# A change to a kernel

A Trainium2 kernel in raw Bass. Each change is traced through the code before it is run; then its result is given, and at the end why.

## The inputs

From the reference program:

~~~python
kernel_name = 'mk_flamingo_gated_d4_seqx_r8_97fbf6'
~~~

The reference program's inputs, by name, type and shape:

~~~text
x: float32 [2, 512, 128]
ctx_1024: float32 [2, 77, 128]
mask_1x1xSxS2_bk1: bool [1, 1, 512, 77]
mask_BxSx1_ik1: int32 [2, 512, 1]
g_xattn: float32 [4]
g_ffn: float32 [4]
L0_xattn_Wq: float32 [128, 128]
L0_xattn_Wk: float32 [128, 128]
L0_xattn_Wv: float32 [128, 128]
L0_xattn_Wp: float32 [128, 128]
L0_xattn_bp: float32 [128]
L0_xattn_lq1: float32 [4]
L0_xattn_lk1: float32 [4]
L0_xattn_lq2: float32 [4]
L0_xattn_lk2: float32 [4]
L0_xattn_subln_w: float32 [8]
L0_ffn_router_w: float32 [128, 8]
L0_ffn_w1: float32 [8, 128, 512]
L0_ffn_w2: float32 [8, 512, 128]
L1_xattn_Wq: float32 [128, 128]
L1_xattn_bq: float32 [128]
L1_xattn_Wk: float32 [128, 128]
L1_xattn_bk: float32 [128]
L1_xattn_Wv: float32 [128, 128]
L1_xattn_bv: float32 [128]
L1_xattn_Wo: float32 [128, 128]
L1_xattn_bo: float32 [128]
L1_ffn_W_r: float32 [128, 128]
L1_ffn_W_k: float32 [128, 128]
L1_ffn_W_v: float32 [128, 128]
L1_ffn_mu_r: float32 [128]
L1_ffn_mu_k: float32 [128]
L2_xattn_Wq: float32 [128, 128]
L2_xattn_bq: float32 [128]
L2_xattn_Wk: float32 [128, 128]
L2_xattn_bk: float32 [128]
L2_xattn_Wv: float32 [128, 128]
L2_xattn_bv: float32 [128]
L2_xattn_Wo: float32 [128, 128]
L2_xattn_bo: float32 [128]
L2_ffn_router_w: float32 [8, 128]
L2_ffn_router_bias: float32 [8]
L2_ffn_sw1: float32 [128, 256]
L2_ffn_sw3: float32 [128, 256]
L2_ffn_sw2: float32 [256, 128]
L2_ffn_ew1: float32 [8, 128, 128]
L2_ffn_ew2: float32 [8, 128, 128]
L3_xattn_Wq: float32 [128, 128]
L3_xattn_bq: float32 [128]
L3_xattn_Wk: float32 [128, 128]
L3_xattn_bk: float32 [128]
L3_xattn_Wv: float32 [128, 128]
L3_xattn_bv: float32 [128]
L3_xattn_Wo: float32 [128, 128]
L3_xattn_bo: float32 [128]
L3_ffn_mosa_router_w: float32 [128, 8]
L3_ffn_mosa_wqkv: float32 [128, 8, 192]
L3_ffn_mosa_wo: float32 [512, 128]
L3_ffn_dense_wqkv: float32 [128, 8, 192]
L3_ffn_dense_wo: float32 [512, 128]
~~~

## The kernel

This version passes the check below. Parts that the changes do not touch are left out, as marked.

~~~python
from contextlib import ExitStack
import numpy as np
import concourse.bass as bass
from concourse import mybir
F32 = mybir.dt.float32
I32 = mybir.dt.int32
U8 = mybir.dt.uint8
ALU = mybir.AluOpType
ACT = mybir.ActivationFunctionType
AX = mybir.AxisListType
D = 128
B = 2
T = 512
N = B * T
NT = N // 128
TB = T // 128
SK = 77
# ... lines 18 to 25 left out
        dict(layer=2, nsub=2, nh=8, scale=8 ** -0.5),
        dict(layer=3, nsub=2, nh=4, scale=128 ** -0.5)]
# ... lines 28 to 36 left out
WIDE0 = 32 * NG
def chunk0(g, c):
# ... lines 39 to 49 stand in the diff
SEL = T // 8
# ... lines 51 to 58 stand in the diff
NS = len(TURNS) * PAIRS
def tiles_done(n):
    r, i = divmod(n, len(TURNS))
    return TB * r + (1, 2, 4)[i]
RING = [("pair", 0), ("turn", 0), ("pair", 1)]
# ... lines 64 to 67 left out
def ring_banks(kind, n):
    at = 2 * (RING.index((kind, n)) % 2)
# ... lines 70 to 93 left out
BANK7 = [("tokens", 1)] + [f for n in sorted(FILL) for f in FILL[n] if f] + [("spread", 7)]
def fill(n, k):
    return FILL.get(n, (None, None, None))[k]
TURNED_BANK = [None, (4, 5, 7, 5, 7)]
# ... lines 98 to 103 stand in the diff
    return dict(wide=1, keys=1, k_placed=1, values=B, v_placed=B)
def copied(a, u, j):
# ... lines 106 to 115 left out
def columns(*widths):
    at, out = 0, {}
# ... lines 118 to 128 left out
COLS = columns(("g", 8), ("lq1", 4), ("lk1", 4), ("lq2", 4), ("lk2", 4), ("subln", 1), ("bp", 1),
# ... lines 130 to 132 left out
def constants():
# ... lines 134 to 178 left out
    place = 512.0 + np.arange(T)[:, None]
# ... lines 180 to 182 left out
def build(nc, A, out):
    with ExitStack() as ctx:
        sems = {}
        def S(name):
            if name not in sems:
                sems[name] = ctx.enter_context(nc.semaphore(name))
            return sems[name]
        def sb(name, shape, dt=F32):
            return ctx.enter_context(nc.sbuf_tensor(name, shape, dt))
        PS = ctx.enter_context(nc.psum_tensor("PS", [128, 8, 512], F32))
# ... lines 193 to 198 left out
        ctxf = ctxr[:].rearrange("p b k -> p (b k)")
        wa = sb("wa", [128, 4, 4, 128])
        wa0, wa1, wa2, wa3 = (wa[:, n] for n in range(4))
        wqk0 = sb("wqk0", [128, 2, 4 * WIDE0])
        wf1 = sb("wf1", [128, 3, 128])
# ... lines 204 to 218 left out
        mask3f = sb("mask3", [128, N])
        mask3 = mask3f[:].bitcast(I32)
        def C(name, p=128):
            lo, hi = CONST[name]
            return cst[0:p, lo:hi]
# ... lines 224 to 226 left out
        def V(name, p=128, j=None):
            lo, hi = COLS[name]
            return cols[0:p, lo:hi] if j is None else cols[0:p, lo + j:lo + j + 1]
        def R(name):
# ... lines 231 to 236 stand in the diff
        h = [hp[:, b, 1:T + 1] for b in range(B)]
        tg = sb("tg", [128, 8])
        small = sb("small", [128, 16])
# ... lines 240 to 263 left out
        OT = sb("OT", [128, B, 2, T])
        G = OT[:].rearrange("p b z t -> p b (z t)")
        qf = OT[:, 0]
        den = sb("den", [128, 4, T])
# ... lines 268 to 270 left out
        att = sb("att", [128, B, T])
        rms = sb("rms", [128, B, 64])
        rmsr = sb("rmsr", [128, B, TB, 16])
        yb = sb("yb", [128, B, T])
# ... lines 275 to 281 left out
        r8t = sb("r8t", [128, 10, 8])
# ... lines 283 to 285 left out
        GC = [[OT[:, b, n, :] for n in range(2)] for b in range(B)]
        destb = sq[:].rearrange("p b t -> p (b t)")
        gateb = xc[:].rearrange("p b t -> p (b t)")
# ... lines 289 to 297 left out
        QK = [wmoe[:, r * 2 * T:(r + 1) * 2 * T].rearrange("p (j t) -> p j t", j=2) for r in range(2)]
# ... lines 299 to 368 left out
        def arrived(eng, *names):
            for n in sorted({lot[name] for name in names}):
                eng.wait_ge(S(f"loaded_{n}"), 16 * len(loads[n]))
# ... lines 372 to 378 left out
        xb = [x[:, b * T:(b + 1) * T] for b in range(B)]
        @block.tensor
        def _(pe):
            def mm(o, l, r, start=True, stop=True):
                return nc.tensor.matmul(o, l, r, start=start, stop=stop, skip_group_check=True)
            def keep_clock(bank, *widths):
                for w in widths:
                    mm(PS[:, bank, 0:w], ident, cst[:, 0:w])
            def ln_centre(i, b):
                if i > 0:
                    pe.wait_ge(S(f"x_ready_{b}"), i)
# ... lines 390 to 395 stand in the diff
            def layernorm(i):
                for part in (ln_centre, ln_variance):
# ... lines 398 to 419 left out
            def attention0():
                def query(u, bank):
                    s = u % 4
                    mm(PS[0:WIDE0, bank, :], wqk0[:, 0, s * WIDE0:(s + 1) * WIDE0], h[u // 4]).then_inc(S("st_query"), 1)
# ... lines 424 to 461 left out
                def turn(b):
                    pe.wait_ge(S("l0_rms_done"), b + 1)
                    for t in range(TB):
                        last = nc.tensor.transpose(PS[:, 7, t * 128:(t + 1) * 128], ot0[:, b, t, 0:128], ident)
# ... lines 466 to 471 stand in the diff
                for b in range(B):
                    ln_variance(0, b)
                arrived(pe, "ctx", "wa0")
                pe.wait_ge(S("l0_widened"), 4)
# ... lines 476 to 481 stand in the diff
                        c0, m = chunk0(0, c)
                        last = mm(PS[0:m, 6, (2 * b + c) * 128:(2 * b + c) * 128 + 128], ctxr[:, b, c0:c0 + m], wa0[:, 2, :])
# ... lines 484 to 487 left out
                pe.wait_ge(S("ln_h_1"), 1)
# ... lines 489 to 505 left out
                for u in range(NU):
# ... lines 507 to 527 left out
                    if u > 0:
                        if u + 1 < NU:
                            pe.wait_ge(S("st_added"), u + 2)
                        else:
                            pe.wait_ge(S("st_y_placed"), 1)
# ... lines 533 to 537 left out
                ln_centre(1, 0)
                keep_clock(2, 512)
# ... lines 540 to 549 stand in the diff
            def scores2(u, tiles):
# ... lines 551 to 564 left out
            def attention(a, i, w):
# ... lines 566 to 603 left out
                def turn(b):
                    pe.wait_ge(s_("o_taken"), nsub * (b + 1))
                    if b == 1:
                        pe.wait_ge(s_("y_placed"), 1)
                    for t in range(TB):
                        last = nc.tensor.transpose(PS[:, 7, t * 128:(t + 1) * 128], OT[:, b, 0, t * 128:(t + 1) * 128],
                                                   ident)
# ... lines 611 to 616 stand in the diff
                    yield lambda: project(b)
# ... lines 618 to 621 left out
                for u in range(len(units)):
# ... lines 623 to 637 left out
                    if units[u][0] == 1 and u + 1 < len(units):
# ... lines 639 to 648 stand in the diff
                    if s == 0:
                        pe.wait_ge(S(f"ln_h_{b}"), 7)
                    mm(PS[:, bank, :], WIDE[2][:, 0, s * 128:(s + 1) * 128], h[b]).then_inc(S("st_query"), 1)
                def scores(u, half):
                    b, s = divmod(u, 2)
                    pe.wait_ge(S("st_q_placed"), FIRST["q_placed"] + u + 1)
                    if u or half:
                        pe.wait_ge(S("st_max"), FIRST["max"] + 2 * u + half)
# ... lines 657 to 678 left out
                def weigh(u):
                    b, s = divmod(u, 2)
                    pe.wait_ge(S("st_exps"), FIRST["exps"] + 2 * u + 2)
                    if u:
                        pe.wait_ge(S("st_taken"), FIRST["taken"] + u)
# ... lines 684 to 686 left out
                def turn_sums(u):
                    pe.wait_ge(S("st_o_placed"), FIRST["o_placed"] + u + 1)
                    for t in range(TB):
                        last = nc.tensor.transpose(PS[:, SUM_BANK, t * 128:(t + 1) * 128], oT3[:, t * 128:(t + 1) * 128], ident)
                    last.then_inc(S("st_turned_sums"), 1)
                def turn(b):
                    pe.wait_ge(S("st_taken"), FIRST["taken"] + 2 * (b + 1))
# ... lines 694 to 714 stand in the diff
                query(3, SUM_BANK)
# ... lines 716 to 747 stand in the diff
                    for t in range(TB):
                        n = b * TB + t
                        nc.tensor.transpose(PS[:, 4 + b, t * 128:(t + 1) * 128], h[b][:, t * 128:(t + 1) * 128], ident)
# ... lines 751 to 756 stand in the diff
                pe.wait_ge(S("moe_prefix"), 1)
                mm(PS[:, 7, 0:64], C("tri"), rt[:, 3, :], stop=False)
                mm(PS[:, 7, 0:64], C("ones"), rt[:, 4, :], start=False).then_inc(S("moe_cum"), 1)
                arrived(pe, "rows", "wa1")
# ... lines 761 to 784 left out
                last.then_inc(S("moe_slots"), 1)
                for t in range(NT):
                    last = nc.tensor.transpose(PS[:, 6 + t // 4, (t % 4) * 128:(t % 4) * 128 + 128],
                                               r8t[:, 6, t:t + 1].to_broadcast([128, 128]), ident)
# ... lines 789 to 794 stand in the diff
                    if e >= 2:
# ... lines 796 to 820 left out
            def between():
                def lin_query(b):
                    pe.wait_ge(S(f"ln_h_{b}"), 3)
                    mm(PS[:, 4 + 2 * b, :], wa1[:, 0, :], h[b]).then_inc(S("between"), 1)
# ... lines 825 to 829 left out
                def lin_project(b):
                    pe.wait_ge(S("lin_att"), b + 1)
                    mm(PS[:, 4 + 2 * b, :], wa1[:, 3, :], att[:, b, :]).then_inc(S("between"), 1)
                def mixed(b, n, bank):
                    pe.wait_ge(S("wmix"), 4)
                    pe.wait_ge(S(f"ln_h_{b}"), 4)
                    mm(PS[:, bank, :], wmix[:, 2 * n, :], h[b], stop=False)
                    mm(PS[:, bank, :], wmix[:, 2 * n + 1, :], hp[:, b, 0:T], start=False).then_inc(S("between"), 1)
# ... lines 838 to 843 stand in the diff
                combine(2, 1)
                ln_variance(2, 0)
                combine(3, 1)
                combine(4, 1)
# ... lines 848 to 875 stand in the diff
                mix_values(1, 4)
                scores2(0, (2, 3))
                ln_centre(4, 1)
                ln_variance(4, 1)
                query2(1, 0, 4)
                query2(1, 1, 5)
            def experts():
# ... lines 883 to 894 left out
                def downs(n):
# ... lines 896 to 899 left out
                        return
# ... lines 901 to 906 stand in the diff
                        pe.wait_ge(S("ex_summed"), n - 7)
# ... lines 908 to 911 left out
                def logits(b):
                    for t in range(TB):
                        n = b * TB + t
# ... lines 915 to 921 stand in the diff
                pe.wait_ge(S("ln_h_1"), 6)
# ... lines 923 to 932 left out
            def final_layer():
                arrived(pe, "const3", "wd")
                def prepare(r):
                    b, p = divmod(r, 4)
                    at = ring_banks("pair", r).start
# ... lines 938 to 943 left out
                def tokens(b):
# ... lines 945 to 957 left out
                def scores(n):
# ... lines 959 to 965 left out
                    at, to = ring_banks("turn", n).start, 0
# ... lines 967 to 972 left out
                def turn(n):
                    pe.wait_ge(S("d_exps"), 2 * tiles_done(n))
                    if n == 0:
                        pe.wait_ge(S("ln_h_1"), 8)
                        pe.wait_ge(S("sp_work"), 2)
                    else:
                        pe.wait_ge(S("d_turned"), n)
                    blocks = sum(t + 1 for t in TURNS[n % 3])
                    for z in range(2):
                        for c in range(blocks):
                            last = nc.tensor.transpose(PS[:, 4 + z, c * 128:(c + 1) * 128],
                                                       PR[n % 3][:, z, c * 128:(c + 1) * 128], ident)
                    last.then_inc(S("d_groups"), 1)
# ... lines 986 to 1093 left out
                def filler(f):
# ... lines 1095 to 1100 left out
                    elif kind == "spread":
                        spread(n)
                    else:
# ... lines 1104 to 1118 stand in the diff
                pe.wait_ge(S("sp_htok"), 1)
                values(0, 6)
# ... lines 1121 to 1124 left out
                pe.wait_ge(S("ln_h_1"), 8)
# ... lines 1126 to 1155 left out
        def _(act):
            A_ = nc.scalar.activation
# ... lines 1158 to 1164 stand in the diff
                A_(xc[:, b, :], xc[:, b, :], ACT.Exp, scale=-0.5).then_inc(S(f"ln_rstd_{b}"), 1)
            def norm(i, b):
                ln_squares(i, b)
                ln_root(i, b)
# ... lines 1169 to 1173 left out
            def bias(name, s):
                at = COLS[name][0] - COLS["bq2"][0] + s
# ... lines 1176 to 1194 left out
            def attention(a, i):
# ... lines 1196 to 1200 left out
                def project(b):
                    act.wait_ge(s_("projected"), b + 1)
                    A_(yb[:, b, :], PS[:, 7, :], ACT.Identity, bias=small[:, 11 + a:12 + a]).then_inc(s_("y_placed"), 1)
# ... lines 1204 to 1212 left out
                for u, (b, s) in enumerate(units):
# ... lines 1214 to 1224 left out
                    if s == nsub - 1:
                        todo += [nothing]
                        todo += [lambda b=b: project(b)]
# ... lines 1228 to 1233 stand in the diff
                def place(u, bank):
                    act.wait_ge(S("st_query"), FIRST["query"] + u + 1)
                    A_(QA[:, u, :], PS[:, bank, :], ACT.Identity, bias=bias("bq3", u % 2)).then_inc(S("st_q_placed"), 1)
                def weights(u):
                    act.wait_ge(S("st_turned_scores"), FIRST["turned_scores"] + u + 1)
                    for g in (0, 2):
                        A_(PX[u % 2][0:SK, g:g + 2, :], PS[0:SK, KEY_BANKS[g]:KEY_BANKS[g] + 2, :], ACT.Exp,
                           scale=ATTN[2]["scale"]).then_inc(S("st_exps"), 1)
# ... lines 1242 to 1260 stand in the diff
                    nc.scalar.copy(QA0[:, u, :], PS[0:WIDE0, bank, :]).then_inc(S("st_q_placed"), 1)
                def weights(u, c):
                    for g in range(NG):
                        m = chunk0(g, c)[1]
                        act.wait_ge(S("st_turned_scores"), 6 * u + 3 * c + g + 1)
                        A_(P0[3 * c + g][0:m, :], PS[0:m, 3 + g, :], ACT.Exp, scale=0.5).then_inc(S("st_exps"), 1)
# ... lines 1267 to 1271 left out
                def project(b):
                    act.wait_ge(S("st_projected"), b + 1)
                    A_(yb[:, b, :], PS[:, 7, :], ACT.Identity, bias=V("bp")).then_inc(S("st_y_placed"), 1)
# ... lines 1275 to 1282 left out
                A_(small[:, 2:4], small[:, 0:2], ACT.Exp).then_inc(S("gates"), 1)
# ... lines 1284 to 1288 left out
                for u in range(4 * B):
# ... lines 1290 to 1295 left out
                    if u == 7:
                        project(0)
# ... lines 1298 to 1306 stand in the diff
                                   PS[:, 4 + b, :].rearrange("p (t f) -> p t f", t=TB)).then_inc(S("moe_htok"), 1)
                act.wait_ge(S("moe_diff"), 1)
                A_(rt[:, 2, :], rt[:, 1, :], ACT.Exp).then_inc(S("moe_exp"), 1)
# ... lines 1310 to 1312 left out
                A_(kf[:], PS[0:SK, 6, 0:256].rearrange("p (b f) -> p b f", b=B), ACT.Relu, scale=8 ** -0.5).then_inc(S("lin_kf"), 1)
# ... lines 1314 to 1317 left out
                act.wait_ge(S("moe_slots"), 1)
                for k in range(2):
                    nc.scalar.copy(destb[:, k * 512:(k + 1) * 512], PS[:, 4 + k, :]).then_inc(S("moe_bcopied"), 1)
                act.wait_ge(S("moe_slots"), 2)
                for k in range(2):
                    nc.scalar.copy(gateb[:, k * 512:(k + 1) * 512], PS[:, 6 + k, :]).then_inc(S("moe_bcopied"), 1)
                for e in range(E):
# ... lines 1325 to 1327 left out
                    A_(hid[:, e % 2, :], PS[:, 4 + e % 2, :], ACT.Gelu_apprx_tanh).then_inc(S("moe_gelu"), 1)
                act.preload_act_table_set(ROOTS)
            def between():
                def lin_shares(b):
                    act.wait_ge(S("between"), product("den", b))
                    link(A_(xc[:, b, :], PS[:, 2 * b + 1, :], ACT.Ln, bias=C("tiny")))
                    A_(xc[:, b, :], xc[:, b, :], ACT.Exp, scale=-1.0).then_inc(S("lin_rec"), 1)
                def lin_project(b):
                    act.wait_ge(S("between"), product("project", b))
                    A_(yb[:, b, :], PS[:, 4 + 2 * b, :], ACT.Identity, bias=V("bo1")).then_inc(S("lin_y"), 1)
                def mix_gate(b, bank):
                    act.wait_ge(S("between"), product("r", b))
# ... lines 1340 to 1359 stand in the diff
                mix_gate(1, 7)
# ... lines 1361 to 1364 left out
                ln_root(4, 1)
                weights2(0, 2)
                weights2(0, 3)
# ... lines 1368 to 1374 stand in the diff
                    act.wait_ge(S("ex_up"), n + 1)
# ... lines 1376 to 1382 left out
            def final_layer():
                def pair(r):
                    if r >= 2:
                        act.wait_ge(S("d_scores"), 2 * TB * (r - 1))
                    at = ring_banks("pair", r).start
# ... lines 1388 to 1394 left out
                def tokens(b):
# ... lines 1396 to 1401 left out
                def exps(n):
# ... lines 1403 to 1409 left out
                    for k, t in enumerate(TURNS[i]):
                        for z in range(2):
                            A_(PR[n % 3][:, z, to:to + (t + 1) * 128],
                               PS[:, ring_banks("turn", n).start + z, to:to + (t + 1) * 128], ACT.Exp,
                               bias=mxd[:, n % 2, k, z:z + 1],
# ... lines 1415 to 1426 left out
                def sparse(b, s):
# ... lines 1428 to 1439 left out
                    elif s == "swapped":
                        act.wait_ge(S("sp_product"), made(b, s))
                        A_(sps[:, 0, :], PS[64:128, 7, 0:8], ACT.Exp, scale=-1.0).then_inc(S("sp_gate"), 1)
                def soft(b):
                    act.wait_ge(S("sp_diff"), b + 1)
                    A_(spp, sdiff, ACT.Exp, scale=HP ** -0.5).then_inc(S("sp_p"), 1)
# ... lines 1446 to 1451 left out
                        sparse(*f)
# ... lines 1453 to 1461 stand in the diff
                values(0, 1, 6)
# ... lines 1463 to 1489 left out
        def _(dve):
            link = Chain(dve, "dve_own")
# ... lines 1492 to 1498 stand in the diff
            def residual(b, gate):
                v.scalar_tensor_tensor(xb[b], yb[:, b, :], tg[:, gate:gate + 1], xb[b], ALU.mult,
                                       ALU.add).then_inc(S(f"x_ready_{b}"), 1)
            def context(a):
# ... lines 1503 to 1505 left out
                if a == 2:
                    dve.wait_ge(S("l3_set"), 2)
# ... lines 1508 to 1514 left out
                for b in range(B):
                    dve.wait_ge(s_("values"), before(a, "values") + b + 1)
                    for z in range(2):
# ... lines 1518 to 1522 left out
                        at = (n % 4) * 128 + z * 64
# ... lines 1524 to 1540 left out
            def attention(a, i, layer):
# ... lines 1542 to 1556 left out
                def place(b):
                    dve.wait_ge(s_("turned"), b + 1)
                    v.tensor_copy(att[:, b, :], PS[:, 7, :]).then_inc(s_("att_done"), 1)
# ... lines 1560 to 1589 left out
            def attention3():
# ... lines 1591 to 1598 left out
                def add_max(u):
                    dve.wait_ge(S("st_max_turned"), FIRST["max_turned"] + u + 1)
                    v.tensor_tensor(QA[:, u, :], QA[:, u, :], PS[:, MAX_BANK, :], ALU.add).then_inc(S("st_added"), 1)
                def take(u):
                    b, z = divmod(u, 2)
                    dve.wait_ge(S("st_turned_sums"), FIRST["turned_sums"] + u + 1)
# ... lines 1605 to 1607 left out
                    v.tensor_tensor(dst.rearrange("p t (g f) -> p t g f", g=4), o[:, :, :, 0:16],
# ... lines 1609 to 1619 stand in the diff
                add_max(0)
                maxima(1, 0)
# ... lines 1622 to 1638 stand in the diff
                    for s in range(4):
                        at = (s % 2) * 154 + b * SK
# ... lines 1641 to 1645 left out
                def values():
                    dve.wait_ge(S("pool_set"), POOL_SET["first"])
                    vm = C("vmask0", CUT).rearrange("p (c f) -> p c f", c=2)
                    for b in range(B):
                        for c in range(2):
                            m = chunk0(0, c)[1]
                            at = (2 * b + c) * 128
# ... lines 1653 to 1699 left out
                def place(b):
                    dve.wait_ge(S("st_turned"), b + 1)
                    v.tensor_scalar(att[:, b, :], PS[:, 7, :], small[:, 5:6], None, ALU.mult).then_inc(S("st_att_done"), 1)
                def add(b):
                    dve.wait_ge(S("st_y_placed"), b + 1)
                    residual(b, 0)
# ... lines 1706 to 1711 stand in the diff
                    dve.wait_ge(S("gates"), 2)
                    link(v.tensor_tensor(small[:, 4:5], small[:, 3:4], small[:, 2:3], ALU.subtract))
                    link(v.tensor_scalar(small[:, 4:5], small[:, 4:5], -LAMBDA_INIT, None, ALU.add))
                    link(v.tensor_scalar(small[:, 5:6], V("subln"), 1.0 - LAMBDA_INIT, None, ALU.mult))
# ... lines 1716 to 1721 stand in the diff
                maxima(0, 0)
# ... lines 1723 to 1757 left out
            def moe():
# ... lines 1759 to 1771 left out
                ins.then_inc(S("moe_prefix"), 1)
# ... lines 1773 to 1778 stand in the diff
                link(v.tensor_tensor(rt[:, 7, :], C("slot0"), rt[:, 3, :], ALU.mult))
                link(v.tensor_reduce(r8t[:, 3, :], v3(rt[:, 7, :]), AX.X, ALU.add))
                link(v.tensor_scalar(r8t[:, 4, :], r8t[:, 2, :], float(CAP), 4096.0, ALU.is_gt, ALU.mult))
# ... lines 1782 to 1784 left out
                for t in range(NT):
# ... lines 1786 to 1789 left out
                    v.tensor_scalar(G[:, t % 2, :], pool_iota[:], r8t[:, 5, t:t + 1], None,
                                    ALU.is_equal).then_inc(S("moe_G"), 1)
                dve.wait_ge(S("moe_gathered"), NT)
                for k in range(2):
# ... lines 1794 to 1813 stand in the diff
                    v.tensor_scalar(qf[:, b, :], qf[:, b, :], 0.0, 1e-6, ALU.max, ALU.add).then_inc(S("lin_qf"), 1)
                def lin_divide(b):
                    dve.wait_ge(S("lin_rec"), b + 1)
                    dve.wait_ge(S("between"), product("num", b))
                    v.tensor_tensor(att[:, b, :], PS[:, 2 * b, :], xc[:, b, :], ALU.mult).then_inc(S("lin_att"), 1)
                def lin_add(b):
                    dve.wait_ge(S("lin_y"), b + 1)
                    residual(b, 1)
                def mix_square(b, bank):
                    dve.wait_ge(S("between"), product("k", b))
                    link(v.tensor_scalar(att[:, b, :], PS[:, bank, :], 0.0, None, ALU.max))
                    v.tensor_tensor(att[:, b, :], att[:, b, :], att[:, b, :], ALU.mult).then_inc(S("mix_k2"), 1)
                def mix_add(b, bank):
                    dve.wait_ge(S("between"), product("v", b))
                    dve.wait_ge(S("mix_gate"), b + 1)
                    link(v.scalar_tensor_tensor(yb[:, b, :], PTB[:, 4 + b, :], 1.0, PS[:, bank, :], ALU.add, ALU.mult))
                    v.scalar_tensor_tensor(xb[b], yb[:, b, :], small[:, 14:15], xb[b], ALU.mult,
                                           ALU.add).then_inc(S(f"x_ready_{b}"), 1)
# ... lines 1832 to 1836 left out
                ln_scale(2, 0)
                place_tokens(6, 1)
                lin_features(0)
# ... lines 1840 to 1855 stand in the diff
                mix_add(1, 4)
                masked2(0, 2)
                ln_scale(4, 1)
                masked2(0, 3)
            def experts():
# ... lines 1861 to 1888 left out
                for n in range(4, 20):
# ... lines 1890 to 1893 left out
                    for t in range(TB):
                        at = (b * TB + t) * 8 + e
# ... lines 1896 to 1905 left out
            def final_layer():
# ... lines 1907 to 1924 left out
                def rope_queries():
                    first = QK[0][:, 0, :]
# ... lines 1927 to 1943 left out
                def norm(r):
                    b, q = divmod(r, 4)
                    dve.wait_ge(S("d_spread"), r + 1)
                    dve.wait_ge(S("d_taken"), r + 1)
                    v.tensor_tensor(AVT[:, b, q, :], AVT[:, b, q, :], PS[:, 7, :], ALU.mult).then_inc(S("d_normed"), 1)
# ... lines 1949 to 1953 left out
                def one_hots(b, *tiles):
                    for t in tiles:
                        at = t * 16 + b * 8
# ... lines 1957 to 2029 left out
                def last_add(b, bank):
                    dve.wait_ge(S("last_y"), b + 1)
                    v.scalar_tensor_tensor(xb[b], PS[:, bank, :], tg[:, 7:8], xb[b], ALU.mult,
                                           ALU.add).then_inc(S(f"x_ready_{b}"), 1)
                def filler(f):
                    if f is None or f[0] == "values":
                        return
                    if f[0] == "spread":
                        norm(f[1])
# ... lines 2039 to 2046 stand in the diff
                        maxima(n + 1)
# ... lines 2048 to 2054 left out
                    if n == 4:
                        v.tensor_scalar(wk, wk, -BIG, None, ALU.is_equal).then_inc(S("sp_selected"), 1)
# ... lines 2057 to 2073 left out
            v.tensor_reduce(small[:, 0:1], small[:, 8:12], AX.X, ALU.add).then_inc(S("lam_dots"), 1)
            dve.wait_ge(S("lam_dots"), 1)
            link(v.tensor_tensor(small[:, 8:12], V("lq2"), V("lk2"), ALU.mult))
            v.tensor_reduce(small[:, 1:2], small[:, 8:12], AX.X, ALU.add).then_inc(S("lam_dots"), 1)
# ... lines 2078 to 2087 left out
        def _(pool):
# ... lines 2089 to 2176 left out
            g.tensor_copy(mask3f[:], mask3).then_inc(S("pool_set"), 1)
            for z in range(2):
                pool.wait_ge(S("pool_set"), POOL_SET["mask3"] + z)
                g.memset(den[64 * z + ROT:64 * z + 64], 0.0).then_inc(S("pool_set"), 1)
            pool.wait_ge(S("pool_set"), POOL_SET["last"])
            pool.wait_ge(S("x_ready_0"), 2)
            g.memset(mxn3, 0.0).then_inc(S("l3_set"), 1)
# ... lines 2184 to 2186 left out
            pool.wait_ge(S("pool_set"), POOL_SET["cleared"])
            for j in range(2):
# ... lines 2189 to 2194 stand in the diff
    A = {}
    A["xT"] = i["x"].reshape(N, D).T
# ... lines 2197 to 2258 left out
~~~

## The check

Each version is built for the chip and then run in the instruction-level simulator with its race detector on. The run must end, and the outputs must be finite and agree with the reference within bounds. A version can fail by a data race, a semaphore race, a deadlock, NaN or inf, wrong values, a read of memory that it has not written, or a refusal by the build. The simulator fills memory that was never written with NaN and refuses most reads of bytes that still belong to an earlier tile.

## Change 1, to the kernel above

~~~diff
--- before.py
+++ after.py
@@ -39,11 +39,13 @@
     return (c * CUT, min(CUT, GK - c * CUT))
 PREFETCHED = (1, 5, 7)
 def spread_bank(i, b):
-    return {(7, 1): 4, (3, 1): 7, (4, 1): 7}.get((i, b), 2 * b + 1)
+    return {(7, 1): 4, (4, 1): 7}.get((i, b), 2 * b + 1)
 def centre_bank(i, b):
     if b and i in PREFETCHED:
         return 5
-    return 6 if (i, b) in ((3, 1), (4, 1)) else 2 * b
+    return {(3, 0): 5, (3, 1): 7, (4, 1): 6}.get((i, b), 2 * b)
+CENTRED_BIAS = {(1, 1): 8, (3, 0): 9, (3, 1): 9, (5, 1): 10}
+CENTRED = dict(first=1, all=5)
 NHD = 8
 HP = 64
 ROT = 32
@@ -51,8 +53,8 @@
 def made(b, s):
     return SPARSE.index((b, s)) + 1
 PAIRS = B * NHD // 2
-BETWEEN = [("query", 0), ("den", 0), ("num", 0), ("project", 0), ("query", 1), ("k", 0), ("den", 1), ("num", 1),
-           ("r", 0), ("v", 0), ("project", 1), ("k", 1), ("r", 1), ("v", 1)]
+BETWEEN = [("query", 0), ("den", 0), ("num", 0), ("project", 0), ("k", 0), ("query", 1), ("r", 0), ("den", 1),
+           ("num", 1), ("v", 0), ("project", 1), ("k", 1), ("r", 1), ("v", 1)]
 def product(name, b):
     return BETWEEN.index((name, b)) + 1
 TURNS = [(3,), (2,), (0, 1)]
@@ -98,6 +100,7 @@
 DVE_CHUNKS = [None, (0,)]
 ROW_BANKS, MAX_BANK, SUM_BANK, KEY_BANKS = (0, 1), 2, 3, (4, 5, 6, 7)
 NU3 = 4
+PROJECT_BANKS = (2, 6)
 FIRST = dict(query=8, q_placed=8, scores=16, max=16, max_turned=8, added=8, turned_scores=48, exps=48, weighed=8,
              o_placed=8, turned_sums=8, taken=8, turned=2, att_done=2, projected=2, y_placed=2)
 def signals(c):
@@ -231,6 +234,7 @@
             lo, hi = ROWS[name]
             return rows[0:1, lo:hi]
         ident = C("ident")
+        WC = [wa0[:, 0, :]] + [ctxf[:, 128 * n:128 * n + 128] for n in range(3)]
         sq = sb("sq", [128, B, T])
         xc = sb("xc", [128, B, T])
         hp = sb("hp", [128, B, T + 1])
@@ -390,6 +394,12 @@
                 elif b == 0:
                     arrived(pe, "xT", "const")
                 mm(PS[:, centre_bank(i, b), :], C("center"), xb[b]).then_inc(S(f"ln_centered_{b}"), 1)
+            def join_x(i, b):
+                if i > 1:
+                    pe.wait_ge(S(f"x_ready_{b}"), i - 1)
+                mm(PS[:, centre_bank(i, b), :], C("center"), xb[b], stop=False)
+            def join_att(i, b):
+                mm(PS[:, centre_bank(i, b), :], WC[i // 2], att[:, b, :], start=False).then_inc(S(f"ln_centered_{b}"), 1)
             def ln_variance(i, b):
                 pe.wait_ge(S(f"ln_sq_{b}"), i + 1)
                 mm(PS[:, spread_bank(i, b), :], C("mean"), sq[:, b, :]).then_inc(S(f"ln_var_{b}"), 1)
@@ -466,6 +476,8 @@
                     last.then_inc(S("st_turned"), 1)
                 def project(b):
                     pe.wait_ge(S("st_att_done"), b + 1)
+                    if b == 1:
+                        join_att(1, 1)
                     mm(PS[:, 7, :], wa0[:, 3, :], att[:, b, :]).then_inc(S("st_projected"), 1)
                 for b in range(B):
                     ln_centre(0, b)
@@ -476,6 +488,7 @@
                 for s in range(4):
                     last = mm(PS[0:WIDE0, 4 + s // 2, (s % 2) * 154:(s % 2) * 154 + 154],
                               wqk0[:, 1, s * WIDE0:(s + 1) * WIDE0], ctxr[:, :, 0:SK])
+                last = mm(PS[:, 4, 400:401], C("center"), V("bp"))
                 last.then_inc(S("l0_keys"), 1)
                 for b in range(B):
                     for c in range(2):
@@ -540,10 +553,9 @@
                 ln_variance(1, 0)
                 keep_clock(2, 512, 512)
                 turn(1)
-                keep_clock(2, 512)
+                pe.wait_ge(S("centred"), CENTRED["first"])
+                join_x(1, 1)
                 project(1)
-                keep_clock(2, 512, 512)
-                pe.wait_ge(S("st_y_placed"), B)
             def query2(b, n, bank):
                 pe.wait_ge(S(f"ln_h_{b}"), 5)
                 mm(PS[:, bank, :], WIDE[1][:, 0, n * 128:(n + 1) * 128], h[b]).then_inc(S("at_query"), 1)
@@ -611,6 +623,8 @@
                     last.then_inc(s_("turned"), 1)
                 def project(b):
                     pe.wait_ge(s_("att_done"), b + 1)
+                    if b == 1:
+                        join_att(i + 1, 1)
                     mm(PS[:, 7, :], w[:, 3, :], att[:, b, :]).then_inc(s_("projected"), 1)
                 def ending(b):
                     yield lambda: turn(b)
@@ -639,10 +653,10 @@
                         step()
                 ln_centre(i + 1, 0)
                 step()
+                join_x(i + 1, 1)
                 ln_variance(i + 1, 0)
                 while todo:
                     step()
-                pe.wait_ge(s_("y_placed"), B)
             def attention3():
                 def query(u, bank):
                     b, s = divmod(u, 2)
@@ -694,21 +708,19 @@
                     if b == 0:
                         pe.wait_ge(S("st_added"), FIRST["added"] + NU3)
                     else:
-                        pe.wait_ge(S("st_y_placed"), FIRST["y_placed"] + 1)
+                        pe.wait_ge(S("x_ready_0"), 7)
                     for t in range(TB):
                         last = nc.tensor.transpose(PS[:, MAX_BANK, t * 128:(t + 1) * 128], OT[:, b, 0, t * 128:(t + 1) * 128],
                                                    ident)
                     last.then_inc(S("st_turned"), 1)
-                def project(b):
-                    pe.wait_ge(S("st_att_done"), FIRST["att_done"] + b + 1)
-                    mm(PS[:, MAX_BANK, :], wa3[:, 3, :], att[:, b, :]).then_inc(S("st_projected"), 1)
                 layernorm(6)
                 pe.wait_ge(S("at_k_placed"), 2)
                 query(0, 4)
-                query(1, 5)
+                query(1, 7)
                 pe.wait_ge(S("l3_set"), 2 + 5)
                 pe.wait_ge(S("pool_set"), POOL_SET["last"])
                 pe.wait_ge(S("l3_set"), 2 + 5 + 1)
+                pe.wait_ge(S("ln_h_1"), 7)
                 scores(0, 0)
                 query(2, 6)
                 scores(0, 1)
@@ -716,32 +728,37 @@
                 turn_max(0)
                 scores(1, 0)
                 for u in range(NU3):
+                    if u == 3:
+                        turn(0)
                     turned_scores(u)
                     if u + 1 < NU3:
                         scores(u + 1, 1)
+                    if u == 3:
+                        pe.wait_ge(S("st_att_done"), FIRST["att_done"] + 1)
+                        join_att(7, 0)
                     if u > 0:
                         turn_sums(u - 1)
                     if u + 1 < NU3:
                         turn_max(u + 1)
                     if u + 2 < NU3:
                         scores(u + 2, 0)
+                    if u == 2:
+                        pe.wait_ge(S("l3_set"), 8 + 2)
+                        join_x(7, 0)
                     if u == 3:
-                        turn(0)
-                        keep_clock(ROW_BANKS[0], 512)
-                        project(0)
+                        project3(0)
                     weigh(u)
-                ln_centre(7, 0)
+                ln_variance(7, 0)
                 turn_sums(NU3 - 1)
-                ln_variance(7, 0)
+                pe.wait_ge(S("l3_set"), 8 + 4)
+                join_x(7, 1)
                 turn(1)
-                keep_clock(KEY_BANKS[0], 512)
-                project(1)
+            def project3(b):
+                mm(PS[:, PROJECT_BANKS[b], :], wa3[:, 3, :], att[:, b, :]).then_inc(S("st_projected"), 1)
             def moe():
                 arrived(pe, "rw0")
                 for b in range(B):
-                    if b == 0:
-                        ln_centre(1, 1)
-                    else:
+                    if b == 1:
                         ln_variance(1, 1)
                         keep_clock(2, 512, 512)
                     pe.wait_ge(S(f"ln_h_{b}"), 2)
@@ -751,6 +768,7 @@
                         last = mm(PS[:, 6, n * 8:n * 8 + 8], h[b][:, t * 128:(t + 1) * 128], rw0[:, 0:8])
                     last.then_inc(S("moe_logits"), 1)
                 pe.wait_ge(S("moe_htok"), 2)
+                pe.wait_ge(S("st_y_placed"), B)
                 context(1, wa2, "bv2")
                 pe.wait_ge(S("at_k_placed"), 1)
                 keep_clock(0, 512)
@@ -789,6 +807,8 @@
                 last.then_inc(S("moe_slots"), 1)
                 arrived(pe, "w1", "w2")
                 pe.wait_ge(S("at_v_placed"), 4)
+                mm(PS[:, 3, 256:257], C("center"), V("bo1"))
+                mm(PS[:, 3, 257:258], C("center"), small[:, 12:13]).then_inc(S("moe_slots"), 1)
                 pe.wait_ge(S("moe_ein"), 2)
                 pe.wait_ge(S("moe_bcopied"), 4)
                 def up(e):
@@ -838,6 +858,7 @@
                 def mix_values(b, bank):
                     pe.wait_ge(S("mix_k2"), b + 1)
                     mm(PS[:, bank, :], wf1[:, 2, :], att[:, b, :]).then_inc(S("between"), 1)
+                pe.wait_ge(S("centred"), CENTRED["all"])
                 combine(0, 1)
                 combine(1, 1)
                 ln_centre(2, 0)
@@ -848,28 +869,33 @@
                 lin_query(0)
                 combine(5, 1)
                 lin_sums(0)
+                join_x(3, 0)
                 combine(6, 1)
                 combine(7, 1)
+                pe.wait_ge(S("lin_att"), 1)
+                join_att(3, 0)
+                ln_centre(2, 1)
+                ln_variance(3, 0)
                 lin_project(0)
-                ln_centre(2, 1)
-                ln_centre(3, 0)
                 ln_variance(2, 1)
-                ln_variance(3, 0)
-                keep_clock(5, 512)
+                arrived(pe, "wf1")
+                pe.wait_ge(S("lin_y"), 1)
+                mixed(0, 1, 4)
                 lin_query(1)
-                arrived(pe, "wf1")
-                mixed(0, 1, 4)
+                mixed(0, 0, 0)
                 lin_sums(1)
-                mixed(0, 0, 0)
                 mix_values(0, 1)
+                join_x(3, 1)
+                pe.wait_ge(S("lin_att"), 2)
+                join_att(3, 1)
                 lin_project(1)
                 ln_centre(4, 0)
-                ln_centre(3, 1)
+                ln_variance(3, 1)
                 ln_variance(4, 0)
-                ln_variance(3, 1)
                 pe.wait_ge(S("at_k_placed"), 1)
                 query2(0, 0, 4)
                 query2(0, 1, 5)
+                pe.wait_ge(S("lin_y"), 2)
                 mixed(1, 1, 6)
                 scores2(0, (0, 1))
                 mixed(1, 0, 7)
@@ -901,6 +927,7 @@
                     pe.wait_ge(S("ex_act"), n + 1)
                     if n == 4:
                         pe.wait_ge(S("ex_prod"), 4)
+                        pe.wait_ge(S("at_y_placed"), B)
                     if n == 6:
                         pe.wait_ge(S("ex_sig"), 1)
                     if n >= 8:
@@ -915,7 +942,6 @@
                         last = mm(PS[:, 6, n * 8:n * 8 + 8], h[b][:, t * 128:(t + 1) * 128], rw0[:, 8:16])
                     return last
                 pe.wait_ge(S("ln_h_0"), 6)
-                ln_centre(5, 1)
                 logits(0)
                 ln_variance(5, 1)
                 ups(0)
@@ -1104,15 +1130,17 @@
                         sparse(*f)
                 pe.wait_ge(S("ln_h_0"), 8)
                 prepare(0)
-                pe.wait_ge(S("st_y_placed"), FIRST["y_placed"] + B)
                 pe.wait_ge(S("pool_set"), POOL_SET["swap"])
+                pe.wait_ge(S("st_att_done"), FIRST["att_done"] + B)
                 for j in (1, 0):
                     mm(PS[:, 2 + j, :], wswap[j], h[0]).then_inc(S("d_swapped"), 1)
+                join_att(7, 1)
+                project3(1)
                 prepare(1)
-                ln_centre(7, 1)
+                ln_variance(7, 1)
                 router(0)
-                ln_variance(7, 1)
                 scores(0)
+                pe.wait_ge(S("x_ready_1"), 7)
                 tokens(0)
                 pe.wait_ge(S("sp_work"), 1)
                 values(1, 7)
@@ -1158,7 +1186,9 @@
             link = Chain(act, "act_own")
             def ln_squares(i, b):
                 act.wait_ge(S(f"ln_centered_{b}"), i + 1)
-                A_(sq[:, b, :], PS[:, centre_bank(i, b), :], ACT.Square).then_inc(S(f"ln_sq_{b}"), 1)
+                at = CENTRED_BIAS.get((i, b))
+                plus = {} if at is None else dict(bias=small[:, at:at + 1])
+                A_(sq[:, b, :], PS[:, centre_bank(i, b), :], ACT.Square, **plus).then_inc(S(f"ln_sq_{b}"), 1)
             def ln_root(i, b):
                 act.wait_ge(S(f"ln_var_{b}"), i + 1)
                 link(A_(xc[:, b, :], PS[:, spread_bank(i, b), :], ACT.Ln, bias=C("eps")))
@@ -1228,6 +1258,7 @@
                     if b == 1 and u + 1 < len(units):
                         step()
                 norm(i + 1, 0)
+                ln_squares(i + 1, 1)
                 while todo:
                     step()
             def attention3():
@@ -1242,19 +1273,15 @@
                 def sums(u):
                     act.wait_ge(S("st_weighed"), FIRST["weighed"] + u + 1)
                     nc.scalar.copy(oT3, PS[:, SUM_BANK, :]).then_inc(S("st_o_placed"), 1)
-                def project(b):
-                    act.wait_ge(S("st_projected"), FIRST["projected"] + b + 1)
-                    A_(yb[:, b, :], PS[:, MAX_BANK, :], ACT.Identity, bias=small[:, 13:14]).then_inc(S("st_y_placed"), 1)
                 layernorm(6)
-                for u, bank in enumerate((4, 5, 6, SUM_BANK)):
+                for u, bank in enumerate((4, 7, 6, SUM_BANK)):
                     place(u, bank)
                 for u in range(NU3):
                     weights(u)
                     if u == 3:
-                        project(0)
+                        ln_squares(7, 0)
                     sums(u)
-                norm(7, 0)
-                project(1)
+                ln_root(7, 0)
             def attention0():
                 def place(u, bank):
                     act.wait_ge(S("st_query"), u + 1)
@@ -1298,9 +1325,10 @@
                 sums(4 * B - 1)
                 norm(1, 0)
                 root(1)
+                ln_squares(1, 1)
                 project(1)
             def moe():
-                norm(1, 1)
+                ln_root(1, 1)
                 for b in range(B):
                     act.wait_ge(S("moe_logits"), b + 1)
                     nc.scalar.copy(htok[:, b * TB:(b + 1) * TB, :],
@@ -1340,20 +1368,20 @@
                     A_(PTB[:, 4 + b, :], PS[:, bank, :], ACT.Tanh, scale=0.5).then_inc(S("mix_gate"), 1)
                 norm(2, 0)
                 lin_shares(0)
+                ln_squares(3, 0)
+                ln_squares(2, 1)
+                ln_root(3, 0)
                 lin_project(0)
-                ln_squares(2, 1)
-                ln_squares(3, 0)
                 ln_root(2, 1)
-                ln_root(3, 0)
-                lin_shares(1)
                 act.preload_act_table_set(TANHS)
                 mix_gate(0, 0)
                 act.preload_act_table_set(ROOTS)
+                lin_shares(1)
+                ln_squares(3, 1)
+                ln_squares(4, 0)
+                ln_root(3, 1)
+                ln_root(4, 0)
                 lin_project(1)
-                ln_squares(4, 0)
-                ln_squares(3, 1)
-                ln_root(4, 0)
-                ln_root(3, 1)
                 place2(0, 0, 4)
                 place2(0, 1, 5)
                 act.preload_act_table_set(TANHS)
@@ -1368,7 +1396,7 @@
                 place2(1, 0, 4)
                 place2(1, 1, 5)
             def experts():
-                norm(5, 1)
+                ln_root(5, 1)
                 act.wait_ge(S("ex_logits"), 1)
                 A_(rt[:, 0, :], PS[:, 6, 0:64], ACT.Sigmoid).then_inc(S("ex_sig"), 1)
                 for n in range(20):
@@ -1453,9 +1481,9 @@
                 pair(0)
                 pair(1)
                 ln_squares(7, 1)
+                ln_root(7, 1)
                 act.wait_ge(S("sp_cleared"), 1)
                 router(0)
-                ln_root(7, 1)
                 tokens(0)
                 values(1, 0, 7)
                 exps(0)
@@ -1492,7 +1520,17 @@
             v = nc.vector
             def ln_scale(i, b):
                 dve.wait_ge(S(f"ln_rstd_{b}"), i + 1)
-                v.tensor_tensor(h[b], PS[:, centre_bank(i, b), :], xc[:, b, :], ALU.mult).then_inc(S(f"ln_h_{b}"), 1)
+                at = CENTRED_BIAS.get((i, b))
+                centred_x = PS[:, centre_bank(i, b), :]
+                if at is None:
+                    last = v.tensor_tensor(h[b], centred_x, xc[:, b, :], ALU.mult)
+                else:
+                    last = v.scalar_tensor_tensor(h[b], centred_x, small[:, at:at + 1], xc[:, b, :], ALU.add, ALU.mult)
+                last.then_inc(S(f"ln_h_{b}"), 1)
+            def centred(n, w, gate):
+                link(v.tensor_reduce(small[:, n:n + 1], w, AX.X, ALU.add))
+                link(v.tensor_scalar(small[:, n:n + 1], small[:, n:n + 1], -1.0 / D, None, ALU.mult))
+                v.tensor_scalar(WC[n], w, small[:, n:n + 1], tg[:, gate:gate + 1], ALU.add, ALU.mult).then_inc(S("centred"), 1)
             def layernorm(i):
                 for b in range(B):
                     ln_scale(i, b)
@@ -1609,11 +1647,13 @@
                                     rec3[:].unsqueeze(3).to_broadcast([128, TB, 4, 16]), ALU.mult).then_inc(S("st_taken"), 1)
                 def place(b):
                     dve.wait_ge(S("st_turned"), FIRST["turned"] + b + 1)
-                    v.tensor_copy(att[:, b, :], PS[:, MAX_BANK, :]).then_inc(S("st_att_done"), 1)
+                    v.tensor_tensor(att[:, b, :], PS[:, MAX_BANK, :], mask3f[:, b * T:(b + 1) * T],
+                                    ALU.mult).then_inc(S("st_att_done"), 1)
                 def add(b):
-                    dve.wait_ge(S("st_y_placed"), FIRST["y_placed"] + b + 1)
-                    link(v.tensor_tensor(yb[:, b, :], yb[:, b, :], mask3f[:, b * T:(b + 1) * T], ALU.mult))
-                    residual(b, 3)
+                    dve.wait_ge(S("st_projected"), FIRST["projected"] + b + 1)
+                    dve.wait_ge(S("l3_set"), 8 + 2 * (b + 1))
+                    v.scalar_tensor_tensor(xb[b], PS[:, PROJECT_BANKS[b], :], tg[:, 3:4], xb[b], ALU.mult,
+                                           ALU.add).then_inc(S(f"x_ready_{b}"), 1)
                 layernorm(6)
                 maxima(0, 0)
                 maxima(0, 1)
@@ -1622,17 +1662,18 @@
                 for u in range(NU3):
                     if u + 1 < NU3:
                         maxima(u + 1, 1)
+                    if u == 3:
+                        place(0)
                     if u > 0:
                         take(u - 1)
                     if u + 1 < NU3:
                         add_max(u + 1)
                     if u + 2 < NU3:
                         maxima(u + 2, 0)
-                place(0)
                 add(0)
                 take(NU3 - 1)
+                ln_scale(7, 0)
                 place(1)
-                ln_scale(7, 0)
                 add(1)
             def attention0():
                 def keys(b):
@@ -1706,6 +1747,9 @@
                 for b in range(B):
                     ln_scale(0, b)
                 dve.wait_ge(S("l0_keys"), 1)
+                dve.wait_ge(S("gates"), 1)
+                dve.wait_ge(S("lam_dots"), 2)
+                v.tensor_scalar(small[:, 8:9], PS[:, 4, 400:401], tg[:, 0:1], None, ALU.mult)
                 for b in range(B):
                     keys(b)
                 def gates():
@@ -1716,6 +1760,7 @@
                     link(v.tensor_scalar(small[:, 6:7], V("mur"), -1.0, 1.0, ALU.mult, ALU.add))
                     link(v.tensor_scalar(small[:, 7:8], V("muk"), -1.0, 1.0, ALU.mult, ALU.add))
                     link(v.tensor_scalar(small[:, 14:15], tg[:, 5:6], 0.5, None, ALU.mult))
+                    centred(0, wa0[:, 3, :], 0)
                 dve.wait_ge(S("l0_values"), 1)
                 values()
                 NU = 4 * B
@@ -1773,6 +1818,7 @@
                 dve.wait_ge(S("moe_exp"), 1)
                 link(v.tensor_reduce(r8t[:, 7, :], v3(rt[:, 2, :]), AX.X, ALU.add))
                 link(v.reciprocal(r8t[:, 6, :], r8t[:, 7, :]))
+                link(v.tensor_scalar(r8t[:, 6, :], r8t[:, 6, :], tg[:, 4:5], None, ALU.mult))
                 dve.wait_ge(S("moe_cum"), 1)
                 link(v.tensor_tensor(rt[:, 6, :], PS[:, 7, 0:64], rt[:, 3, :], ALU.mult))
                 link(v.tensor_reduce(r8t[:, 2, :], v3(rt[:, 6, :]), AX.X, ALU.add))
@@ -1794,20 +1840,28 @@
                     v.tensor_copy(ein[:, k * 512:(k + 1) * 512], PS[:, k, :]).then_inc(S("moe_ein"), 1)
                 context(2)
                 dve.wait_ge(S("moe_bcopied"), 4)
+                arrived(dve, "wa1", "wa2", "wa3")
                 for e in range(E):
                     place_tokens(e, 0)
                     dve.wait_ge(S("moe_down"), e + 1)
                     v.tensor_copy(eo[:, e, :], PS[:, 6 + e % 2, 0:128]).then_inc(S("moe_eo"), 1)
+                    if 1 <= e <= 3:
+                        centred(e, (wa1, wa2, wa3)[e - 1][:, 3, :], e)
+                    elif e == 4:
+                        dve.wait_ge(S("moe_slots"), 3)
+                        v.tensor_scalar(small[:, 9:10], PS[:, 3, 256:257], tg[:, 1:2], None, ALU.mult)
+                        v.tensor_scalar(small[:, 10:11], PS[:, 3, 257:258], tg[:, 2:3], None, ALU.mult)
+                        v.tensor_scalar(small[:, 11:12], small[:, 13:14], tg[:, 3:4], None, ALU.mult).then_inc(S("centred"), 1)
             def place_tokens(e, b):
                 if e >= 2:
                     dve.wait_ge(S("moe_combined"), E * b + e - 1)
-                v.tensor_scalar(GC[b][e % 2], destb[:, b * T:(b + 1) * T], C("slotid")[:, e:e + 1], None,
-                                ALU.is_equal).then_inc(S("moe_GT"), 1)
+                tokens = slice(b * T, (b + 1) * T)
+                v.scalar_tensor_tensor(GC[b][e % 2], destb[:, tokens], C("slotid")[:, e:e + 1], gateb[:, tokens],
+                                       ALU.is_equal, ALU.mult).then_inc(S("moe_GT"), 1)
             def between():
                 def moe_add(b):
                     dve.wait_ge(S("moe_combined"), E * (b + 1))
-                    link(v.tensor_tensor(yb[:, b, :], gateb[:, b * T:(b + 1) * T], PS[:, 2 + b, :], ALU.mult))
-                    residual(b, 4)
+                    v.tensor_tensor(xb[b], xb[b], PS[:, 2 + b, :], ALU.add).then_inc(S(f"x_ready_{b}"), 1)
                 def lin_features(b):
                     dve.wait_ge(S("between"), product("query", b))
                     link(v.tensor_scalar(qf[:, b, :], PS[:, 4 + 2 * b, :], V("bq1"), 8 ** -0.5, ALU.add, ALU.mult))
@@ -1840,16 +1894,16 @@
                 place_tokens(7, 1)
                 lin_divide(0)
                 moe_add(1)
+                ln_scale(3, 0)
                 lin_add(0)
                 ln_scale(2, 1)
-                ln_scale(3, 0)
+                mix_square(0, 4)
                 lin_features(1)
-                mix_square(0, 4)
+                mix_add(0, 1)
                 lin_divide(1)
-                mix_add(0, 1)
+                ln_scale(3, 1)
+                ln_scale(4, 0)
                 lin_add(1)
-                ln_scale(4, 0)
-                ln_scale(3, 1)
                 mix_square(1, 6)
                 masked2(0, 0)
                 masked2(0, 1)
@@ -2039,8 +2093,8 @@
                     else:
                         sparse(*f)
                 rope_queries()
+                ln_scale(7, 1)
                 maxima(0)
-                ln_scale(7, 1)
                 maxima(1)
                 for n in range(1, NS + 1):
                     if n + 1 < NS:
@@ -2189,6 +2243,12 @@
                 g.tensor_copy(wswap[j].rearrange("p (z w) -> p z w", z=2)[:, :, 0:ROT],
                               wd[:, 256 + 64 * j:320 + 64 * j].rearrange("p (z w) -> p z w", z=2)).then_inc(S("pool_set"), 1)
             differences()
+            for b in range(B):
+                pool.wait_ge(S(f"ln_centered_{b}"), 7)
+                g.tensor_scalar(yb[:, b, :], mask3f[:, b * T:(b + 1) * T], small[:, 11:12], None,
+                                ALU.mult).then_inc(S("l3_set"), 1)
+                pool.wait_ge(S("l3_set"), 8 + 2 * b + 1)
+                g.tensor_tensor(xb[b], xb[b], yb[:, b, :], ALU.add).then_inc(S("l3_set"), 1)
             final_layer()
 def layout(i):
     f = np.float32
~~~

### Trace

1. Hunks, in order.
 - `spread_bank`, `centre_bank`: (3,1) spreads into bank 3; centres (3,0) bank 5, (3,1) bank 7, (4,1) bank 6. New `CENTRED_BIAS`, `CENTRED`.
 - `BETWEEN` reordered; `PROJECT_BANKS = (2, 6)`; `WC` on `wa0[:, 0]` and 384 columns of `ctxf`.
 - PE: `join_x`, `join_att`; the projection of `bp` into bank 4 column 400; waits on `centred`.
 - PE `attention`, `attention3`, `moe`, `between`, `experts`, `final_layer`: moved centres, projections and waits.
 - ACT: biased squares, reordered squares and roots; `project` gone from attention3.
 - DVE: `centred`, biased `ln_scale`, masked `place`, gated `place_tokens`, shorter `moe_add`, new `add`.
 - Pool: masked bias added to `xb[b]`, `l3_set` 9 to 12.

2. Algebra. `centred` subtracts each row's mean over the 128 output columns of `w[:, 3, :]` and scales by the gate. The matmul computes lhsT.T @ rhs, so this centres over output features. `WC[i // 2]` gives 0,1,2,3 for i=1,3,5,7, matching wa0..wa3 and gates 0..3. Biases: column 8 from `bp` gate 0, 9 from `bo1` gate 1, 10 from `small[:, 12:13]` gate 2. For i=7 the bias goes into x uncentred and masked, and the key is rightly absent from `CENTRED_BIAS`. Values agree.

3. Attention0 end. Does `small[:, 8:9]` collide with the lambda scratch `small[:, 8:12]`? `dve.wait_ge(S("lam_dots"), 2)` closes that. `tg` is guarded by `gates` >= 1; whether the tanh is the first of the two increments is in lines left out. Column 400 lies beyond the keys' 308 columns, in a group of its own. Whether PE's `arrived(pe, "ctx", "wa0")` covers `cols` too is in lines left out.

4. `join_x(1, 1)` fills bank 5, last used by scores that ACT exponentiated before the weighing. The group stays open until `join_att(1, 1)`; only `st_att_done` and nothing in bank 5 lies between. ACT squares bank 5, then `project(1)` reads bank 7. PE moe b=0 writes banks 4 and 6; b=1 transposes into bank 5 only after `ln_h_1` >= 2. `ln_root(1, 1)` waits for a variance that needs the arrival of `rw0`, `ln_h_0` and `ln_sq_1`. No cycle. The moved `st_y_placed` wait precedes `context`, where bank 7 may be used.

5. `centred(1..3)` overwrite the context. Do PE reads remain? DVE has passed `context(2)` and `moe_down` >= e+1, after every context matmul on PE's in-order queue. `ctxf` width: its shape is left out, though three groups of 77 keys in two batches would be 462 columns, above 384. `centred` counts: 1 in `gates`, 2,3,4 at e=1..3, 5 at e=4, as `all=5`. Of the scratch `small[:, n]`, n=2 and 3 are dead once `gates` has read them, and n=0 and 1 once ACT's `Exp` has, for which it waits.

6. Bank 3 columns 256 and 257: written before `moe_slots` 3, read at e=4. `combine(0, 1)` starts a group in bank 3, behind `pe.wait_ge(S("centred"), CENTRED["all"])`. ACT waits for 1 and 2, DVE for 3, all increments on PE. Closed.

7. `place_tokens` now reads `gateb` = `xc`. ACT writes `xc[:, 0]` only after `ln_centre(2, 0)`, which needs `x_ready_0` 2, hence all combines of b=0. `xc[:, 1]` likewise after `x_ready_1` 2. The gate factor 4 is in `r8t[:, 6]`, so `moe_add` needs no gate. One SBUF input and one PSUM input there; legal.

8. `BETWEEN` against PE: query0 1, den0 2, num0 3, project0 4, k0 5, query1 6, r0 7, den1 8, num1 9, v0 10, project1 11, k1 12, r1 13, v1 14. It matches.

9. Banks in `between`, b=0. `join_x(3, 0)` opens bank 5; combines 6 and 7 use bank 3; `join_att` waits `lin_att` 1. `ln_variance(3, 0)` into bank 1: den was read before `lin_rec`, hence before `lin_att`. `lin_project(0)` bank 4 follows `lin_qf`; `mixed(0, 1, 4)` follows `lin_y` 1. `mixed(0, 0, 0)` overwrites bank 0 after `lin_divide(0)`. Does `ln_root(3, 0)` overwrite `xc[:, 0]` while the divide reads it? Its chain starts at `join_att`, after `lin_att`. Closed.

10. b=1. `lin_sums(1)` writes banks 3 and 2 after `ln_h_1` 3. `join_x(3, 1)` uses bank 7, released when `eo` was copied. `ln_centre(4, 0)` waits `x_ready_0` 4, so r0 and v0 are consumed. Deadlock over ACT's order? ACT: gate(0) needs 7, shares(1) needs 8, squares(3,1) needs `lin_att` 2. DVE reaches `lin_divide(1)` after `mix_add(0, 1)`, which needs 10 and the gate; PE issues 7 to 10 without needing that divide. `lin_project(1)` on ACT comes after root(4,0), and PE waits `lin_y` 2 only after both variances. No cycle. `mixed(1, 0, 7)` waits `ln_h_1` >= 4, which frees bank 7.

11. Attention 2. `join_x(5, 1)` waits `x_ready_1` 4. ACT's new `ln_squares(5, 1)` precedes the remaining steps: it needs `join_att`, which needs DVE `place(1)` and PE `turn(1)`. `turn(1)` needs `y_placed` 1, given by ACT `project(0)`, which must already precede `norm(5, 0)` since that needs `x_ready_0` 5. No cycle. `experts` waits `at_y_placed` at n=4; later stages after `ln_h_1` 6 are also behind ACT's project. The bank of `ups(0)` is left out.

12. Attention 3. Is bank 0 free for `join_x(7, 0)` at u=2? Its last scores (3,1) are issued at u=2, and `turn_max(3)`, between them and `join_x(7, 0)`, waits `st_max` 16+8, after that read. u=3: `turn(0)` into bank 2 waits `st_added` 12; DVE `place(0)` comes before `take(2)`, and PE waits for it before `turn_sums(2)`, so the orders agree. `project3(0)` reuses bank 2 after `place(0)`. `turn(1)` waits `x_ready_0` 7, after `add(0)` read bank 2.

13. Pool: `ln_centered_b` >= 7 is the LN6 read. `l3_set`: 8 to 9, 10, then 11, 12; waits 9, 11, PE 10, 12, DVE 10, 12. `yb` was last read before `x_ready` 6. The DVE add follows `project3`, hence `join_x`. Ordered.

14. Final layer. Bank 5 stays open from `join_x(7, 1)` through `turn(1)` (2), `prepare(0)` (0, 1) and the swaps (2, 3); `st_att_done` 4 covers `place(1)`'s read of bank 2. `project3(1)` writes bank 6, whose exps `weigh(3)` awaited. `ln_variance(7, 1)` takes bank 4. DVE `ln_scale(7, 1)` before `maxima(0)` needs PE work issued before `scores(0)`. The bank of `router(0)` is not printed; its visible product is in bank 7. `tokens(0)` waits `x_ready_1` 7.

15. No printed line gives a fault. The riskiest new access is `join_x(7, 0)` into row bank 0 with the group open across u=3; the `st_max` wait in `turn_max(3)` closes it. Residual doubt lies in left-out lines: the order of `gates`, PE's arrival of `cols`, and the banks of `ups` and `router`. The forecast is a pass.

Verdict before the run: it passes the check (chance of passing: 77 in 100).

### Result

The version passed the check. It also gave the right result on a Trainium2 chip.

## Why change 1 passed

A near version failed with a data race:

~~~text
RaceCondition: Single-core race (core 0)
WRITE(x) without proper synchronization with prior op READ(x) which is PE instruction #845, but this WRITE is only synchronized with PE instructions through #840.
Prior Instruction I-1437 :  PE Matmult wait:S[x_ready_0]>=6 out=[dt.float32@PS_set:[[4096, 128], [1, 512]]] in=[dt.float32@x_set:[[1024, 128], [1, 512]], dt.float32@cst_set+128:[[1341, 128], [1, 128]]] start_tensor_calc=True stop_tensor_calc=True tile_size=(128, 128) tile_position=(0, 0)  update:S[ln_centered_0]++1
[cut]
~~~

From that version to this one:

~~~diff
--- before.py
+++ after.py
@@ -2245,5 +2245,5 @@
             differences()
             for b in range(B):
-                pool.wait_ge(S(f"x_ready_{b}"), 6)
+                pool.wait_ge(S(f"ln_centered_{b}"), 7)
                 g.tensor_scalar(yb[:, b, :], mask3f[:, b * T:(b + 1) * T], small[:, 11:12], None,
                                 ALU.mult).then_inc(S("l3_set"), 1)
~~~

The change adds a second writer of `x`. After `differences()`, Pool runs `g.tensor_tensor(xb[b], xb[b], yb[:, b, :], ALU.add)`, while `ln_centre(6, b)` on PE reads the same `xb[b]`.

The passing version waits on `pool.wait_ge(S(f"ln_centered_{b}"), 7)`. `ln_centre(6, b)` makes the seventh increment, attached to the very matmul that reads `xb[b]`. The Trainium skill's PSUM page says that an update attached to an engine instruction fires on its completion, so the read is over.

The near version waits for `x_ready_{b}` at 6. PE waits for that same value before it reads, so the value frees reader and writer together. Pool's next wait, `l3_set` at 9, covers only its own `g.tensor_scalar`. The message says this: the unordered read is PE instruction #845, a matmul with `wait:S[x_ready_0]>=6` and `update:S[ln_centered_0]++1`, while the write is ordered only through #840. The message gives only the semaphores of batch 0; the loop makes batch 1 alike.

Later accesses are held too. `join_x(7, b)` waits for `l3_set` 10 or 12, and DVE's `add(b)` waits for the same count and for `st_projected`, which PE raises after `join_x`.

The trace in hindsight. The forecast was right. Step 13 decided it: "`ln_centered_b` >= 7 is the LN6 read", with `l3_set` counts 9 to 12 and PE and DVE waits at 10 and 12. Recounted, they hold.



Step 15 ranks `join_x(7, 0)` in bank 0 as riskiest; the near run shows the Pool write to `x` as a proven risk, which step 13 closed in one clause without saying that `x_ready_b` at 6 would fail.

Steps 3, 5, 11 and 14 lean on left-out lines: the order of `gates`, the width of `ctxf`, the banks of `ups` and `router`. The simulator pass settles these for the checker, and the chip run gave the right result.

To carry over. When a change lets another engine update a tensor in place, check that its wait proves the last reader complete, as one for a semaphore raised by that reader does, and is not only for the one that also releases that reader.
